# A change to a kernel

A Trainium2 kernel in raw Bass. Each change is traced through the code before it is run; then its result is given, and at the end why.

## The inputs

From the reference program:

~~~python
kernel_name = 'mk_adaln_ffn_d1_seqx_r2_5ca7ce'
_drawn_inputs = setup_inputs
def setup_inputs(seed: int=0):
    np.random.seed(seed)
    _w = jnp.asarray
    def _rec_inputs():
        import jax
        import jax.numpy as jnp
        _rk = jax.random.key(seed)
        x = -7.109e-05 + 0.9999 * jax.random.normal(jax.random.fold_in(_rk, 1), (32, 128, 2048), jnp.float32)
        _lenS = 128 - jax.random.randint(jax.random.fold_in(_rk, 7), (32,), 0, max(1, 128 // 4) + 1, jnp.int32)
        _lenS2 = 128 - jax.random.randint(jax.random.fold_in(_rk, 8), (32,), 0, max(1, 128 // 4) + 1, jnp.int32)
        itok_B_0_30 = jax.random.randint(jax.random.fold_in(_rk, 11), (32,), 0, 31, jnp.int32)
        return (x, itok_B_0_30)
    x, itok_B_0_30 = _rec_inputs()
    def _L0_cond_setup():
        import jax, jax.numpy as jnp
        import numpy as np
        B, C, D, T, S = (64, 128, 128, 2048, 32)
        key = jax.random.key(seed)
        k1, k2, k3 = jax.random.split(key, 3)
        x = jax.random.normal(k1, (B, C, T), dtype=jnp.float32)
        subjects = jax.random.randint(k2, (B,), 0, S, dtype=jnp.int64)
        weights = jax.random.normal(k3, (S, C, D), dtype=jnp.float32) * (1.0 / np.sqrt(C))
        return {'x': x, 'subjects': subjects, 'weights': weights}
    _L0_cond_all = _L0_cond_setup()
    _L0_cond_in = {k: v for k, v in _L0_cond_all.items() if k in ('weights',)}
    del _L0_cond_all
    def _L0_ffn_setup():
        import jax, jax.numpy as jnp
        import numpy as np
        BATCH, TOK, DIM, OUT = (4, 1024, 2048, 2048)
        E, R, TOP_K = (8, 16, 2)
        SCALING = 16.0 / R
        key = jax.random.key(seed)
        ks = jax.random.split(key, 6)
        return {'x': jax.random.normal(ks[0], (BATCH, TOK, DIM), dtype=jnp.float32), 'W_base': jax.random.normal(ks[1], (OUT, DIM), dtype=jnp.float32) / np.sqrt(DIM), 'b_base': jax.random.normal(ks[2], (OUT,), dtype=jnp.float32) * 0.01, 'W_gate': jax.random.normal(ks[3], (E, DIM), dtype=jnp.float32) * 0.01, 'A': jax.random.normal(ks[4], (E, R, DIM), dtype=jnp.float32) / np.sqrt(DIM), 'B': jax.random.normal(ks[5], (OUT, OUT // OUT * R * 0 + R), dtype=jnp.float32)[None].repeat(E, 0) * 0.0 + jax.random.normal(ks[5], (E, OUT, R), dtype=jnp.float32) * 0.02}
    _L0_ffn_all = _L0_ffn_setup()
    _L0_ffn_in = {k: v for k, v in _L0_ffn_all.items() if k in ('W_base', 'b_base', 'W_gate', 'A', 'B')}
    del _L0_ffn_all
    return {'x': x, 'itok_B_0_30': itok_B_0_30, 'L0_cond_weights': _L0_cond_in['weights'], 'L0_ffn_W_base': _L0_ffn_in['W_base'], 'L0_ffn_b_base': _L0_ffn_in['b_base'], 'L0_ffn_W_gate': _L0_ffn_in['W_gate'], 'L0_ffn_A': _L0_ffn_in['A'], 'L0_ffn_B': _L0_ffn_in['B']}
def setup_inputs(seed=0):
    import zlib
    import numpy as np
    out = dict(_drawn_inputs(seed))
    spreads = {}
    factors = {'L0_ffn_b_base': 8.0}
    for name, (base, spread) in spreads.items():
        noise = np.random.default_rng([zlib.crc32(name.encode()), seed]).standard_normal(out[name].shape)
        drawn = base * np.exp(spread * noise) if base else spread * noise
        out[name] = jnp.asarray(drawn.astype(out[name].dtype))
    for name, factor in factors.items():
        out[name] = (out[name] * factor).astype(out[name].dtype)
    return out
~~~

## The kernel

This version passes the check below. Parts that the changes do not touch are left out, as marked.

~~~python
from contextlib import ExitStack
import concourse.bass as bass
from concourse import mybir
P = 128
NB = 32
T = 2048
O = 2048
NP = NB // 2
KH = T // 2
C4 = 4
Q = C4 * P
NSTEP = 2 * NP
# ... lines 13 to 15 left out
NU = 8
# ... lines 17 to 33 left out
NPROD = 7
A11, S1, A12, S2, A22, S4, S3 = range(NPROD)
B11, T1, B21, T2, T4, B22, T3 = range(NPROD)
# ... lines 37 to 40 left out
def adaln_ffn_kernel(nc, x, idx, w_cond, w_base, b_base, w_gate, a_lora, b_lora, out):
# ... lines 42 to 45 left out
    wt_dram = nc.dram_tensor("wt_scratch", [NPROD, 2, P, 2, C4, Q], F16, kind="Internal").ap()
    inv_dram = nc.dram_tensor("inv_scratch", [P, O], BF16, kind="Internal").ap()
    with ExitStack() as ctx:
# ... lines 49 to 54 left out
        TT = sb("TT", [P, NPROD, 2, 2, C4, Q], F16)
# ... lines 56 to 75 left out
        pieces = late_words[:, 0:1344].bitcast(F16).rearrange("p (i q n) -> p i q n", i=NPIECE, q=NPROD)
# ... lines 77 to 101 left out
        agb_pow2 = sb("agb_pow2", [P, 1])
        agb_rpow2 = sb("agb_rpow2", [P, 1])
        b_scale = sb("b_scale", [P, 1])
        top1 = sb("top1", [P, 2, 1])
        shifted = sb("shifted", [P, 2, E])
        exps = sb("exps", [P, 2, E])
        exp_sum = sb("exp_sum", [P, 2, 1])
        found = sb("found", [P, 2, E])
        first = sb("first", [P, 2, 1])
        pick1 = sb("pick1", [P, 2, E])
        rest = sb("rest", [P, 2, E])
        rest_max = sb("rest_max", [P, 2, 1])
        pick2 = sb("pick2", [P, 2, E])
        top_p = sb("top_p", [P, 2, E])
        top_sum = sb("top_sum", [P, 2, 1])
        rtop = sb("rtop", [P, 2, 1])
        route = sb("route", [P, 2, E])
        hw_max = sb("hw_max", [P, 2, 1])
        hw_clamped = sb("hw_clamped", [P, 2, 1])
        hw_pow2 = sb("hw_pow2", [P, 2, 1])
        hw_rpow2 = sb("hw_rpow2", [P, 2, 1])
        hw_inv = sb("hw_inv", [P, 2])
        BX = [bank("bank_x0"), bank("bank_x1")]
        BY = [bank("bank_y0"), bank("bank_y1")]
        BZ = bank("bank_z")
        BD = bank("bank_d")
# ... lines 128 to 136 stand in the diff
        xp_rows = XP[:, :, :, :].rearrange("p a b n -> p (a b n)").bitcast(F32).rearrange("p (s n) -> p s n", s=2)
        af_rows = AF[:, :, :].rearrange("p (s t) n -> p s (t n)", t=2)
        early_rows = [xr_rows[:, 1, :], xr_rows[:, 2, :], bias[:, 0:KH], bias[:, KH:2 * KH]]
        def rows_of(g, i):
            if g < NU // 2:
                return early_rows[(2 * g + i) % 4]
            return (X, af_rows, xp_rows, af_rows)[g - NU // 2][:, i, :]
        slot_rows = SO[:, :, :, :, :].rearrange("p s a c n -> p s (a c n)").bitcast(F32)
        def c12_of(g):
            return slot_rows[:, 7, :] if g >= NU // 2 else PC[:, 0, :]
        def t_full(g, q):
            if g >= NU // 2:
                return {T1: slot_rows[:, 8, :], T3: late_words[:, 784:1296], T2: XR[:, 4, :], T4: XR[:, 5, :]}[q]
            return {T1: PC[:, 1, :], T3: PC[:, 2, :], T2: TM[:, 0, :], T4: TM[:, 1, :]}[q]
        WINDOWS = []
        for g in range(NU):
            WINDOWS += [(g, (0, 1, 2, 3))] if g == WHOLE else [(g, (0, 1)), (g, (2, 3))]
        SAVED = (B11, B22, B21, T1, T3, T2, T4)
        full = [AF[:, 2 * i:2 * i + 2, :].rearrange("p a n -> p (a n)") for i in range(2)]
        def window_of(n):
            return WINDOWS[n - 1] if 0 < n <= len(WINDOWS) else (None, ())
        def window_ahead(n):
            return WINDOWS[n] if n < len(WINDOWS) else (None, ())
        def halves(row, chunks):
            return row.rearrange("p (a n) -> p a n", a=2)[:, :, chunks[0] * P:(chunks[-1] + 1) * P]
        def n_window(g, c):
            return 1 + [i for i, (unit, chunks) in enumerate(WINDOWS) if unit == g and c in chunks][0]
        late = [TT[:, q, 1, :, :, :].rearrange("p s c n -> p (s c n)") for q in range(NPROD)]
# ... lines 165 to 206 left out
        t_in = [[sem(f"t{i}_{q}_in") for q in range(NPROD)] for i in range(2)]
# ... lines 208 to 227 left out
        p_copied = sem("p_copied")
        t_done = sem("t_done")
# ... lines 230 to 248 left out
        w_lo = sem("w_lo")
        w_sum = sem("w_sum")
        w_sum_hi = sem("w_sum_hi")
        w_sum_lo = sem("w_sum_lo")
# ... lines 253 to 257 left out
        a_copied = sem("a_copied")
# ... lines 259 to 281 left out
        def slot(n, q):
            return (NPROD * n + q) % SLOTS
        def n_prod(n, s, q):
            return 2 * NPROD * n + NPROD * s + q + 1
        P1_COPY, P5_COPY, U2_COPY, P4_COPY = range(4)
        def n_copy(n, s, i):
            return 4 * (2 * n + s) + i + 1
        C11, C12, C21, C22 = range(4)
        def n_tile(n, s, c):
            return 4 * (2 * n + s) + c + 1
        def n_s(n, q):
            return NPROD * n + q + 1
# ... lines 294 to 306 left out
        H0_PIECE = piece(NU - 1, C4 - 2, 1)
# ... lines 308 to 310 left out
        def _(sp):
# ... lines 312 to 320 left out
            def load_rows(g):
                k, u = g // NU, g % NU
                s, r = u // 4, u % 4
                for i in range(2):
                    o = s * KH + i * Q + r * P
                    at = (2 * g + i) % 4 + 4 * (g // (NU // 2))
# ... lines 327 to 355 left out
            def store_tile(m):
                n, j = m // 8, m % 8
                p, k = pair(n)
                i, o = tile_of(j)
                if k == 1 and j < 4:
                    sp.wait_ge(d_added, 8 * (n - NP) + j + 1)
                else:
                    sp.wait_ge(r_added, m + 1)
                dst = part_dram if k == 0 else out
                sp.dma_start(dst[2 * p + i, :, o:o + Q], XR[:, xr_slot(m), :]).then_inc(xr_out[xr_slot(m)], 16)
            sp.dma_start(idx_sb[:, :], idx.rearrange("(a b) -> a b", a=1)).then_inc(idx_in, 16)
            load_rows(0)
            sp.wait_ge(idx_in, 16)
            load_x(0)
            sp.dma_start(b_staged.rearrange("p (e n) -> p e n", e=E), b_rows).then_inc(b_in, 16)
            load_rows(1)
            sp.dma_start(a_staged, a_rows).then_inc(a_in, 16)
            sp.dma_start(g_staged, w_gate).then_inc(g_in, 16)
            for g in range(2, NU // 2):
                sp.wait_ge(w_tr, 4 * (g - 1))
                load_rows(g)
            sp.wait_ge(xp_lo, 2)
            load_rows(4)
            for m in range(2):
                load_tile(m)
            sp.wait_ge(w_tr, 4 * (NU // 2))
            sp.dma_start(bias, b_base.rearrange("(a o) -> a o", a=1).to_broadcast([P, O])).then_inc(bias_in, 16)
            for m in range(2, 4):
                load_tile(m)
            sp.wait_ge(s_lo, NPROD)
            load_rows(5)
            sp.wait_ge(b_lo, 1)
            sp.dma_start(bt_dram, BT_first).then_inc(bt_out, 16)
            sp.wait_ge(f_lo, 2)
            sp.dma_start(ft_dram, FT_second.rearrange("p f s n -> p (f s n)")).then_inc(ft_out, 16)
            sp.wait_ge(w_tr, 4 * 5)
# ... lines 392 to 405 stand in the diff
                sp.wait_ge(xr_out[xr_slot(m)], xr_turn(m))
                load_tile(m + NXR)
            sp.wait_ge(xp_lo, 4)
            load_x(2)
            for n in range(NSTEP):
                p, k = pair(n)
                g, chunks = window_of(n)
                if n == NP - 1:
                    sp.wait_ge(h_done, NP)
                    sp.wait_ge(ft_out, 16)
                    sp.dma_start(FT[:, :, :, :].rearrange("p f s n -> p (f s n)"), ft_dram).then_inc(ft_in, 16)
                if chunks:
                    if chunks[0] == 0:
                        store_inv(g)
                    store_piece(g, chunks[0], 0)
                    store_piece(g, chunks[0], 1)
                    store_piece(g, chunks[1], 0)
                    if len(chunks) > 2:
                        store_piece(g, chunks[1], 1)
                for j in range(4 if n == 0 else 0, 8):
                    m = 8 * n + j
                    store_tile(m)
                    if len(chunks) == 2 and j == 0:
                        store_piece(g, chunks[1], 1)
                    if n == NP - 1 and j == 0:
                        sp.wait_ge(bg_out[H0_PIECE], piece_turn(NU - 1, C4 - 2, 1))
# ... lines 432 to 453 left out
                    if n == NP - 1 and j == 3:
                        sp.wait_ge(bg_inv_out, 16 * NU)
# ... lines 456 to 464 left out
        def _(pool):
# ... lines 466 to 477 left out
            def w_lower(g):
                u = g % NU
                for i, q in enumerate((T1, T3, T2, T4)):
                    pool.wait_ge(w_sum_hi, 4 * g + i + 1)
                    nc.gpsimd.tensor_tensor(t_dst(q, u, 1), quads(t_full(g, q)), t_dst(q, u, 0),
                                            ALU.subtract).then_inc(w_sum_lo, 1)
# ... lines 484 to 499 left out
                nc.gpsimd.tensor_tensor(dst[:, 2, 1, :].rearrange("p (c n) -> p c n", n=HW), F21[k],
                                        dst[:, 2, 0, :].rearrange("p (c n) -> p c n", n=HW),
                                        ALU.subtract).then_inc(f_lo, 1)
            def add_r(m):
                n, j = m // 8, m % 8
                if n >= NP:
                    if j >= 4:
                        pool.wait_ge(d_added, 8 * (n - NP) + j + 1)
                    else:
                        pool.wait_ge(xr_in[xr_slot(m)], xr_turn(m))
                pool.wait_ge(r_ready, m + 1)
                nc.gpsimd.tensor_tensor(XR[:, xr_slot(m), :], XR[:, xr_slot(m), :], TM[:, m % 2, :],
                                        ALU.add).then_inc(r_added, 1)
            pool.wait_ge(b_in, 16)
            for k in range(4):
                part = nc.gpsimd.tensor_copy(
                    b_columns[:, k * Q:(k + 1) * Q].rearrange("p (j e r) -> p e j r", j=NJ // 4, e=E),
                    b_staged.rearrange("p (e j r) -> p e j r", e=E, j=NJ)[:, :, k * (NJ // 4):(k + 1) * (NJ // 4), :])
            part.then_inc(b_reordered, 1)
            for g in range(4):
                w_lower(g)
            pool.wait_ge(a_copied, 4)
            pool.wait_ge(f_full, 2)
            for k in range(2):
                ins = nc.gpsimd.tensor_tensor(F21[k], F12[k][:, C4:2 * C4, :], F12[k][:, 0:C4, :], ALU.subtract)
            ins.then_inc(f_sum, 1)
# ... lines 526 to 543 stand in the diff
                    g, chunks = window_of(n)
                    for c in chunks[1:3]:
                        add_up(g, c)
                    add_bias(8 * n + begin)
                    for j in range(begin, 8):
                        if j < 7:
                            add_bias(8 * n + j + 1)
                        add_r(8 * n + j)
                        if j == 0 and len(chunks) > 2:
                            add_up(g, chunks[3])
                else:
                    for j in range(8):
                        add_r(8 * n + j)
        @block.scalar
        def _(act):
            def split_x_hi(n, i):
                if i == 0:
                    act.wait_ge(x_scaled, n + 1)
                    g, chunks = window_of(n - 1)
                    if chunks:
                        act.wait_ge(bg_tr, n_chunk(g, chunks[-1]))
                    if n == 1:
                        act.wait_ge(w_tr, 4 * 7)
                else:
                    act.wait_ge(xs_added, n + 1)
                nc.scalar.activation(XP[:, 0, i, :], X[:, i, :], ACT.Copy, scale=xw_scale[:, i:i + 1])
                nc.scalar.activation(WCP[:, 0, i, :], WC[:, i, :], ACT.Copy,
                                     scale=xw_scale[:, 2 + i:3 + i]).then_inc(xp_hi, 1)
            def copy_a(n, u):
                act.wait_ge(cond_done, 4 * n + u + 1)
                if n > 0 and u == 0:
                    act.wait_ge(s_lo, NPROD * n)
                if n == 1 and u == 0:
                    act.wait_ge(w_tr, 4 * NU)
# ... lines 578 to 582 left out
            def s_upper(n, q):
                m = NPROD * n + q
                if n == 1 and q == S1:
                    act.wait_ge(w_sum_lo, 4 * (NU - 1) + 1)
                if m >= SLOTS:
                    before = m - SLOTS
                    act.wait_ge(prod_done, n_prod(before // NPROD, 1, before % NPROD))
                if q == S2:
                    act.wait_ge(s_sums, 3 * n + 1)
                elif q == S4:
                    act.wait_ge(s_sums, 3 * n + 2)
                elif q == S3:
# ... lines 595 to 598 left out
            def copy_p(n, s, i):
                par = n % 2
                src, q, at, row = ((BX[s], 0, 0, 0), (BY[1], 1, 1, 1), (BX[s], 3, 0, 0), (BZ, 4, 2, 1))[i]
                act.wait_ge(prod_done, n_prod(n, s, q))
                before = 2 * n + s - 1
                if i == P1_COPY and before >= 0:
                    act.wait_ge(t_done, n_tile(before // 2, before % 2, C12))
                elif i == U2_COPY:
                    act.wait_ge(t_done, n_tile(n, s, C11))
                elif i == P5_COPY and before >= 0:
                    act.wait_ge(t_done, n_tile(before // 2, before % 2, C22))
                elif i == P4_COPY and before >= 0:
                    act.wait_ge(t_done, n_tile(before // 2, before % 2, C21))
                nc.scalar.activation(PC[:, at, :], src[:, :], ACT.Copy,
                                     scale=y_inv[:, par, row:row + 1]).then_inc(p_copied, 1)
            def sum_rows(g):
                k, u = g // NU, g % NU
                for i in range(2):
                    at = (2 * g + i) % 4 + 4 * (g // (NU // 2))
                    act.wait_ge(stage_in[at], 16 * (g % (NU // 2) // 2 + 1))
                    junk_at = ((B22, B11) if g >= NU // 2 else (B11, T1))[i]
# ... lines 620 to 623 left out
            def w_upper_first(g):
                k, u = g // NU, g % NU
# ... lines 626 to 634 left out
            def upper(g, i, q):
                act.wait_ge(w_tr, 4 * g + i + 1)
                nc.scalar.activation(t_dst(q, g % NU, 0), quads(bank_of(g, i)[:, :]), ACT.Copy).then_inc(w_first, 1)
            def w_upper_rest(g):
                upper(g, 2, B22)
                upper(g, 3, B21)
                for i, q in enumerate((T1, T3, T2, T4)):
                    act.wait_ge(w_sum, 4 * g + i + 1)
                    if g == NU // 2:
                        if q in (T1, T3):
                            act.wait_ge(f_lo, i + 1)
                        elif q == T2:
# ... lines 647 to 649 left out
                    nc.scalar.activation(t_dst(q, g % NU, 0), quads(t_full(g, q)), ACT.Copy).then_inc(w_sum_hi, 1)
# ... lines 651 to 653 left out
            def sum_rows_ahead(g):
                if g == 0:
                    act.wait_ge(w_sum_lo, 4 * NU)
# ... lines 657 to 672 left out
            def copy_inv_ahead(g):
# ... lines 674 to 676 left out
                nc.scalar.copy(inv_piece, BD[:, 0:2 * P]).then_inc(bg_inv, 1)
            def copy_chunk(g, c):
# ... lines 679 to 681 left out
                else:
                    act.wait_ge(s_lo, NPROD * (n_window(g, c) + 1))
                nc.scalar.activation(full[c % 2][:, 0:Q], BD[:, :], ACT.Copy).then_inc(bg_copied, 1)
            def upper_chunk(g, c):
# ... lines 686 to 693 left out
                nc.scalar.activation(pieces[:, at, :, :], full[c % 2][:, P:8 * P].rearrange("p (q n) -> p q n", q=NPROD),
                                     ACT.Copy).then_inc(bg_hi, 1)
            def load_weights(s, q):
                act.wait_ge(prod_done, n_prod(NP - 1, s, q))
                if s == 1 and q == 0:
                    for part in range(2):
                        act.wait_ge(bg_out[piece(NU - 1, C4 - 1, part)], piece_turn(NU - 1, C4 - 1, part))
                    act.wait_ge(bg_out[piece(NU - 1, C4 - 2, 1)], piece_turn(NU - 1, C4 - 2, 1))
# ... lines 702 to 711 left out
            def copy_features(j):
                act.wait_ge(a_tr, j + 1)
                nc.scalar.activation(F12[j // 2][:, j % 2 * C4:(j % 2 + 1) * C4, 0:ER], quads(BZ[:, :]),
                                     ACT.Copy).then_inc(a_copied, 1)
# ... lines 716 to 735 left out
            lift_s(0, U_S1, S1)
            copy_features(3)
            act.wait_ge(b_copied, 4)
            nc.scalar.activation(BT_first[:, 0:O], b_transposed, ACT.Abs,
                                 accum_out=agb_sum[:, 2:3]).then_inc(agb_sums, 1)
            w_upper(3)
            lift_s(0, U_A12, A12)
            s_upper(0, S2)
            lift_s(0, U_A22, A22)
            sum_rows(4)
            act.wait_ge(g_tr, 1)
            for k in range(2):
                nc.scalar.activation(F12[k][:, :, ER:HW],
                                     BC[:, k * 8 * E:(k + 1) * 8 * E].rearrange("p (c n) -> p c n", c=8),
                                     ACT.Copy).then_inc(f_full, 1)
            act.wait_ge(agb_spread, 2)
            nc.scalar.copy(inv_b[:, :], BD[:, 0:ER]).then_inc(agb_inv, 1)
            s_upper(0, S4)
            s_upper(0, S3)
            nc.scalar.activation(BT_first[:, 0:O], b_transposed, ACT.Copy, scale=b_scale[:, 0:1]).then_inc(b_hi, 1)
            act.wait_ge(f_sum, 1)
            act.wait_ge(cond_done, 4)
            split_f_hi(0, FT[:, :, :, :])
            copy_p(0, 0, P1_COPY)
            split_f_hi(1, FT_second)
            w_upper_first(4)
# ... lines 762 to 769 stand in the diff
            sum_rows(7)
            w_upper(6)
            w_upper_first(7)
# ... lines 773 to 778 stand in the diff
            lift_s(1, U_S1, S1)
            copy_p(0, 1, U2_COPY)
            lift_s(1, U_A12, A12)
            s_upper(1, S2)
            lift_s(1, U_A22, A22)
            sum_rows_ahead(0)
            copy_p(0, 1, P4_COPY)
            scale_rows_ahead(*window_ahead(0))
            s_upper(1, S4)
            s_upper(1, S3)
            for n in range(1, NSTEP):
                more = n + 1 < NSTEP
                g, chunks = window_of(n)
                whole = len(chunks) > 2
                fresh = n == NP - 1
                def paced(s, q):
                    if fresh:
                        load_weights(s, q)
                if chunks and chunks[0] == 0:
                    copy_inv_ahead(g)
                copy_p(n, 0, P1_COPY)
                if n == NP:
                    load_weights(1, 3)
                if n >= NP:
                    act.wait_ge(shifted_ready, n - NP + 1)
                    nc.scalar.activation(exps[:, :, :], shifted[:, :, :], ACT.Exp).then_inc(exps_ready, 1)
# ... lines 805 to 809 left out
                copy_p(n, 0, P5_COPY)
# ... lines 811 to 816 left out
                copy_p(n, 0, U2_COPY)
# ... lines 818 to 820 left out
                if n >= NP:
                    act.wait_ge(hwT_filled, n - NP + 1)
                    nc.scalar.activation(hwT[:, 0, :], BD[:, 0:2 * P], ACT.Copy).then_inc(hwT_hi, 1)
# ... lines 824 to 830 left out
                copy_p(n, 0, P4_COPY)
# ... lines 832 to 839 left out
                if n < NP:
                    lift_s(n + 1, U_S1, S1)
                    paced(0, 4)
                    copy_p(n, 1, P1_COPY)
# ... lines 844 to 847 left out
                    copy_p(n, 1, P5_COPY)
# ... lines 849 to 851 left out
                    copy_p(n, 1, U2_COPY)
                    paced(1, 1)
                    s_upper(n + 1, S3)
                else:
                    copy_p(n, 1, P1_COPY)
                    if more:
                        lift_s(n + 1, U_S1, S1)
                    copy_p(n, 1, P5_COPY)
# ... lines 860 to 863 left out
                    copy_p(n, 1, U2_COPY)
# ... lines 865 to 870 left out
                elif chunks:
                    scale_rows_ahead(g, chunks)
                copy_p(n, 1, P4_COPY)
# ... lines 874 to 877 left out
        def _(dve):
# ... lines 879 to 894 left out
            def find_top(n):
                dve.wait_ge(amax_tr, n + 1)
                link(nc.vector.tensor_reduce(amax_top[:, :], BC[0:4, 0:P], AX_X, ALU.max))
                power_of_two(top_pow2[:, :], amax_top[:, :], top_clamped[:, :])
                if n > 0:
                    dve.wait_ge(amax_spread, n)
                nc.vector.tensor_scalar(top_diag[:, :], ident[0:4, 0:4], top_pow2[:, :], None,
                                        ALU.mult).then_inc(amax_top_ready, 1)
# ... lines 903 to 930 left out
            def finish(n, s, c):
                m = 8 * n + 4 * s + c
                src, at, q, copy, op = ((BY[0], 0, 2, P1_COPY, ALU.add), (BY[1], 0, 5, U2_COPY, ALU.add),
                                        (BX[s], 2, 6, P4_COPY, ALU.subtract), (BX[s], 1, 6, P5_COPY, ALU.add))[c]
                _, o = tile_of(m % 8)
                dve.wait_ge(prod_done, n_prod(n, s, q))
                if n == NP and c == C11:
                    dve.wait_ge(inv_in[s], 16)
                dve.wait_ge(p_copied, n_copy(n, s, copy))
                if m >= 2:
                    dve.wait_ge(r_added, m - 1)
                nc.vector.scalar_tensor_tensor(out=TM[:, m % 2, :], in0=src[:, :],
                                               scalar=y_inv[:, n % 2, c // 2:c // 2 + 1],
                                               in1=PC[:, at, :], op0=ALU.mult, op1=op).then_inc(t_done, 1)
                dve.wait_ge(t_done, m + 1)
                nc.vector.tensor_tensor(TM[:, m % 2, :], TM[:, m % 2, :], inv_w[:, o:o + Q],
                                        ALU.mult).then_inc(r_ready, 1)
# ... lines 948 to 1012 left out
            def split_hwT_lo(n):
                dve.wait_ge(hwT_hi, n - NP + 1)
                nc.vector.scalar_tensor_tensor(out=hwT[:, 1, :], in0=BD[:, 0:2 * P], scalar=1.0, in1=hwT[:, 0, :],
                                               op0=ALU.mult, op1=ALU.subtract).then_inc(hwT_ready, 1)
            def add_delta(n, j):
# ... lines 1018 to 1024 left out
                nc.vector.scalar_tensor_tensor(out=XR[:, xr_slot(m), :], in0=(BD, BH)[j % 2][:, :],
# ... lines 1026 to 1041 left out
            def lower(g, q, src):
                nc.vector.scalar_tensor_tensor(out=t_dst(q, g, 1), in0=quads(src[:, :]), scalar=1.0,
                                               in1=t_dst(q, g, 0), op0=ALU.mult, op1=ALU.subtract).then_inc(w_lo, 1)
# ... lines 1045 to 1047 left out
            def w_first_sum(g):
                q11 = bank_of(g, 1)
                dve.wait_ge(w_first, 4 * g + 2)
                if g > 0:
                    dve.wait_ge(w_sum_lo, 4 * g - 3)
                nc.vector.tensor_tensor(t_full(g, T1), c12_of(g), q11[:, :], ALU.subtract).then_inc(w_sum, 1)
                lower(g, B11, q11)
            def w_other_sums(g):
                q22, q21 = [bank_of(g, i) for i in (2, 3)]
                dve.wait_ge(w_first, 4 * g + 3)
                if g > 0:
                    dve.wait_ge(w_sum_lo, 4 * g - 2)
                nc.vector.tensor_tensor(t_full(g, T3), q22[:, :], c12_of(g), ALU.subtract).then_inc(w_sum, 1)
                if g > 0:
                    dve.wait_ge(w_sum_lo, 4 * g - 1)
# ... lines 1063 to 1066 left out
                if g > 0:
                    dve.wait_ge(w_sum_lo, 4 * g)
# ... lines 1069 to 1091 left out
            def lower_chunk(g, c):
# ... lines 1093 to 1098 left out
                nc.vector.tensor_tensor(pieces[:, at, :, :], full[c % 2][:, P:8 * P].rearrange("p (q n) -> p q n", q=NPROD),
# ... lines 1100 to 1105 left out
            def copy_b(j):
                dve.wait_ge(b_tr, j + 1)
                nc.vector.tensor_copy(
                    b_transposed.rearrange("q (k p j) -> q j k p", k=4, j=NJ)[:, C4 * j:C4 * (j + 1), :, :],
                    quads(BD[:, :]).rearrange("q c (k p) -> q c k p", k=4)).then_inc(b_copied, 1)
            w_scales(0)
            find_maxima(0)
            find_top(0)
# ... lines 1114 to 1128 left out
                                    ALU.mult, ALU.mult).then_inc(g_scaled, 1)
            copy_b(1)
            w_scales(2)
            w_sums_and_lower(1)
            copy_b(2)
            s_lower(0, A11)
            w_scales(3)
            w_sums_and_lower(2)
            copy_b(3)
            s_lower(0, S1)
            sum_s2(0)
            w_sums_and_lower(3)
            agb_scales(2)
            nc.vector.tensor_scalar(b_scale[:, :], agb_rpow2[:, :], TOP, None, ALU.mult)
            nc.vector.tensor_scalar(agb_diag_inv[:, 0:P], ident[:, :], agb_pow2[:, :], 1.0 / TOP,
                                    ALU.mult, ALU.mult).then_inc(agb_diag, 1)
            s_lower(0, A12)
            s_lower(0, S2)
            sum_s4_s3(0)
            s_lower(0, A22)
            s_lower(0, S4)
            s_lower(0, S3)
            w_scales(4)
            dve.wait_ge(b_hi, 1)
            nc.vector.scalar_tensor_tensor(out=BT_first[:, O:2 * O], in0=b_transposed, scalar=b_scale[:, :],
                                           in1=BT_first[:, 0:O], op0=ALU.mult, op1=ALU.subtract).then_inc(b_lo, 1)
# ... lines 1155 to 1178 stand in the diff
            s_lower(1, S1)
            sum_s2(1)
            s_lower(1, A12)
            s_lower(1, S2)
            sum_s4_s3(1)
            s_lower(1, A22)
            finish(0, 1, C12)
            scales_ahead(0)
            s_lower(1, S4)
            s_lower(1, S3)
            find_maxima(2)
            finish(0, 1, C21)
            finish(0, 1, C22)
            for n in range(1, NSTEP):
                more, second = n + 1 < NSTEP, n >= NP
                g, chunks = window_of(n)
                whole = len(chunks) > 2
                ahead, ahead_chunks = window_ahead(n)
                if chunks:
                    add_up_first(g, chunks[0])
                features(n)
                if more:
                    find_top(n + 1)
                if second:
                    route_tokens(n)
                    weigh_features(n)
# ... lines 1205 to 1208 left out
                finish(n, 0, C11)
# ... lines 1210 to 1220 left out
                finish(n, 0, C12)
# ... lines 1222 to 1225 left out
                finish(n, 0, C21)
                finish(n, 0, C22)
# ... lines 1228 to 1231 left out
                if not second:
# ... lines 1233 to 1236 left out
                    finish(n, 1, C11)
# ... lines 1238 to 1242 left out
                else:
# ... lines 1244 to 1249 left out
                    finish(n, 1, C11)
# ... lines 1251 to 1261 left out
                    scales_ahead(ahead)
                if n + 2 < NSTEP:
                    find_maxima(n + 2)
                finish(n, 1, C12)
                if second:
                    add_delta(n, 6)
                    add_delta(n, 7)
                finish(n, 1, C21)
                finish(n, 1, C22)
        @block.tensor
        def _(pe):
            def three(dst, lhs, rhs, start, stop, chained=False):
                nc.tensor.matmul(dst, lhs[0], rhs[0], start=start, stop=False, skip_group_check=chained)
                nc.tensor.matmul(dst, lhs[0], rhs[1], start=False, stop=False, skip_group_check=chained)
                return nc.tensor.matmul(dst, lhs[1], rhs[0], start=False, stop=stop, skip_group_check=chained)
            def spread(g):
                pe.wait_ge(w_diag, g + 1)
                if g > 0:
                    pe.wait_ge(w_inv, g)
                for i in range(2):
                    mm = nc.tensor.matmul(BH[:, i * P:(i + 1) * P], ones[:, :], diag_inv[:, i, :], start=True, stop=True)
                mm.then_inc(w_spread, 1)
            def w_quad(g, i):
                def consumed(unit, what):
                    if what == 0:
                        pe.wait_ge(w_first, 4 * unit + 1)
# ... lines 1288 to 1305 stand in the diff
                    mm = nc.tensor.matmul(bank_of(g, i)[:, c * P:(c + 1) * P],
                                          rows[:, half * Q + c * P:half * Q + (c + 1) * P],
                                          diag[g % 2][:, block_of, :], start=True, stop=True)
                mm.then_inc(w_tr, 1)
            def w_quads(g):
                spread(g)
                for i in range(4):
                    w_quad(g, i)
            def cond(n, u):
                i, half = ((0, 0), (1, 0), (0, 1), (1, 1))[u]
                pe.wait_ge(xp_lo, 2 * n + 1 + i)
                if n > 0 or u > 0:
                    pe.wait_ge(af_copied, 4 * n + u)
                for c in range(C4):
                    ts = slice(half * Q + c * P, half * Q + (c + 1) * P)
                    mm = three(BC[:, c * P:(c + 1) * P], [XP[:, s, i, ts] for s in range(2)],
                               [WCP[:, s, i, :] for s in range(2)], True, True)
                mm.then_inc(cond_done, 1)
            def product(n, s, q):
                before = 2 * n + s - 1
                if s == 0:
                    pe.wait_ge(s_lo, n_s(n, q))
                if n == 0:
                    unit = NU // 2 * (s + 1) - 1
                    if q == 0:
                        pe.wait_ge(w_lo, 3 * unit + 1)
# ... lines 1332 to 1337 stand in the diff
                        pe.wait_ge(w_sum_lo, 4 * unit + 4)
                if n == NP:
                    pe.wait_ge(t_in[s][q], 16)
                if q == 0 and n > 0:
                    pe.wait_ge(t_done, n_tile(n - 1, s, C22))
                elif q == 1 and before >= 0:
                    pe.wait_ge(t_done, n_tile(before // 2, before % 2, C12))
                elif q == 2 and before >= 0:
                    pe.wait_ge(t_done, n_tile(before // 2, before % 2, C11))
                elif q == 3:
                    pe.wait_ge(p_copied, n_copy(n, s, P1_COPY))
                elif q == 4 and before >= 0:
                    pe.wait_ge(p_copied, n_copy(before // 2, before % 2, P4_COPY))
                elif q == 5:
                    pe.wait_ge(p_copied, n_copy(n, s, P5_COPY))
                elif q == 6:
                    pe.wait_ge(p_copied, n_copy(n, s, U2_COPY))
                dst = (BX[s], BY[1], BY[0], BX[s], BZ, BY[1], BX[s])[q]
                opens = q in (0, 1, 2, 4)
                for c in range(C4):
                    mm = three(dst[:, :], [SO[:, slot(n, q), part, c, :] for part in range(2)],
                               [TT[:, q, s, part, c, :] for part in range(2)],
                               opens and c == 0, c == C4 - 1, q not in (2, 4))
                mm.then_inc(prod_done, 1)
            def cond_after(n):
                if n < NP:
# ... lines 1364 to 1370 left out
            def spread_maxima(n):
                pe.wait_ge(amax_top_ready, n + 1)
                nc.tensor.matmul(BC[:, P:P + 4], ones[0:4, :], top_diag[:, :],
                                 start=True, stop=True).then_inc(amax_spread, 1)
# ... lines 1375 to 1389 left out
            def spread_ahead(g):
                pe.wait_ge(bg_diag, g + 1)
                for i in range(2):
                    mm = nc.tensor.matmul(BD[:, i * P:(i + 1) * P], ones[:, :], diag_inv[:, i, :], start=True, stop=True)
                mm.then_inc(bg_spread, 1)
            def turn_chunk(g, c):
# ... lines 1396 to 1400 left out
                for i, (block_of, half) in enumerate(((1, 0), (0, 0), (1, 1), (0, 1))):
                    mm = nc.tensor.transpose(BD[:, i * P:(i + 1) * P],
                                             xp_rows[:, block_of, half * Q + c * P:half * Q + (c + 1) * P], ident[:, :])
                mm.then_inc(bg_tr, 1)
            def transpose_hw(n):
# ... lines 1406 to 1408 left out
                for i in range(2):
                    mm = nc.tensor.transpose(BD[:, i * P:(i + 1) * P], hw[:, i, :], ident[:, :])
                mm.then_inc(hwT_filled, 1)
            def delta(n, j):
# ... lines 1413 to 1417 left out
                elif j == 1:
# ... lines 1419 to 1421 left out
                three((BD, BH)[j % 2][:, :], [hwT[:, part, i * P:(i + 1) * P] for part in range(2)],
                      [BT[:, part, o:o + Q] for part in range(2)], True, True).then_inc(delta_done, 1)
            pe.wait_ge(consts, E + 2)
            def transpose_a(j):
                if j > 0:
                    pe.wait_ge(a_copied, j)
# ... lines 1428 to 1431 left out
            def transpose_b(j):
# ... lines 1433 to 1436 left out
                for c in range(C4):
                    mm = nc.tensor.transpose(BD[:, c * P:(c + 1) * P],
                                             b_columns[:, (C4 * j + c) * P:(C4 * j + c + 1) * P], ident[:, :])
                mm.then_inc(b_tr, 1)
            w_quads(0)
            transpose_maxima(0)
            spread_maxima(0)
            transpose_b(0)
            w_quads(1)
# ... lines 1446 to 1449 left out
            nc.tensor.matmul(BC[:, P:P + E], ones[0:E, :], agb_diag_inv[0:E, P:P + E],
                             start=True, stop=True).then_inc(agb_spread, 1)
            transpose_a(0)
            pe.wait_ge(agb_inv, 1)
            cond(0, U_A11)
            transpose_b(2)
            transpose_a(1)
            w_quads(2)
            transpose_b(3)
            transpose_a(2)
            cond(0, U_S1)
            transpose_a(3)
            w_quads(3)
            cond(0, U_A12)
            product(0, 0, 0)
            cond(0, U_A22)
            pe.wait_ge(g_scaled, 1)
            pe.wait_ge(af_copied, 4)
            for c in range(16):
                mm = nc.tensor.transpose(BC[:, c * E:(c + 1) * E], g_staged[:, c * P:(c + 1) * P], ident[0:E, 0:E])
            mm.then_inc(g_tr, 1)
            pe.wait_ge(agb_diag, 3)
            pe.wait_ge(b_copied, 4)
            nc.tensor.matmul(BD[:, 0:P], ones[:, :], agb_diag_inv[:, 0:P], start=True, stop=True).then_inc(agb_spread, 1)
            product(0, 0, 1)
# ... lines 1475 to 1502 stand in the diff
            for q in range(NPROD):
                product(0, 1, q)
                if 0 < q < 5:
                    cond(1, (None, U_A11, U_S1, U_A12, U_A22)[q])
            spread_ahead(0)
            for n in range(1, NSTEP):
                more, second = n + 1 < NSTEP, n >= NP
                g, chunks = window_of(n)
                ahead, ahead_chunks = window_ahead(n)
                product(n, 0, 0)
                if chunks:
                    turn_chunk(g, chunks[0])
                make_features(n)
                if more:
                    transpose_maxima(n + 1)
                if chunks:
                    turn_chunk(g, chunks[1])
                for q in range(1, NPROD):
                    product(n, 0, q)
                    if len(chunks) > 2 and q < 3:
                        turn_chunk(g, chunks[q + 1])
                    if q == 2 and more:
                        spread_maxima(n + 1)
                    if q == 4 and second:
                        transpose_hw(n)
# ... lines 1528 to 1531 left out
                for q in range(NPROD):
                    product(n, 1, q)
# ... lines 1534 to 1562 left out
~~~

## The check

Each version is built for the chip and then run in the instruction-level simulator with its race detector on. The run must end, and the outputs must be finite and agree with the reference within bounds. A version can fail by a data race, a semaphore race, a deadlock, NaN or inf, wrong values, a read of memory that it has not written, or a refusal by the build. The simulator fills memory that was never written with NaN and refuses most reads of bytes that still belong to an earlier tile.

## Change 1, to the kernel above

~~~diff
--- before.py
+++ after.py
@@ -128,9 +128,7 @@
         BC = bank("bank_c")
         BH = bank("bank_h")
         def bank_of(g, i):
-            if g == NU // 2:
-                return (BX[1], BD)[i % 2]
-            if g > NU // 2:
+            if g >= NU // 2:
                 return (BX[1], BD, BZ, BY[0])[i]
             return (BX[0], BX[1], BY[0], BY[1])[i]
         xr_rows = XR[:, :, :].rearrange("p (s t) n -> p s (t n)", t=2)
@@ -392,14 +390,13 @@
             load_x(1)
             sp.wait_ge(ft_out, 16)
             load_rows(6)
-            store_tile(0)
             sp.wait_ge(w_tr, 4 * 6)
             load_rows(7)
-            for m in range(1, 4):
-                store_tile(m)
             sp.wait_ge(w_sum_lo, 4 * NU)
             load_tile(4)
             load_tile(5)
+            for m in range(4):
+                store_tile(m)
             sp.wait_ge(h_ready, 1)
             sp.dma_start(h_dram[0], h[:, :, :].rearrange("p b n -> p (b n)")).then_inc(h_out, 16)
             for m in range(3):
@@ -526,18 +523,16 @@
             split_f_lo(0, FT[:, :, :, :])
             split_f_lo(1, FT_second)
             pool.wait_ge(bias_in, 16)
+            w_lower(4)
             add_bias(0)
+            w_lower(5)
             add_bias(1)
-            w_lower(4)
-            add_r(0)
+            w_lower(6)
             add_bias(2)
-            w_lower(5)
-            add_r(1)
             add_bias(3)
-            w_lower(6)
-            add_r(2)
-            add_r(3)
             w_lower(7)
+            for m in range(4):
+                add_r(m)
             for n in range(NSTEP):
                 if n < NP:
                     begin = 4 if n == 0 else 0
@@ -762,8 +757,6 @@
             copy_p(0, 0, P5_COPY)
             sum_rows(5)
             w_upper_rest(4)
-            copy_p(0, 0, U2_COPY)
-            copy_p(0, 0, P4_COPY)
             w_upper_first(5)
             sum_rows(6)
             w_upper_rest(5)
@@ -773,6 +766,8 @@
             split_x_hi(1, 0)
             split_x_hi(1, 1)
             w_upper_rest(7)
+            copy_p(0, 0, U2_COPY)
+            copy_p(0, 0, P4_COPY)
             copy_p(0, 1, P1_COPY)
             copy_p(0, 1, P5_COPY)
             lift_s(1, U_A11, A11)
@@ -1155,24 +1150,24 @@
             w_first_sum(4)
             w_scales(5)
             w_other_sums(4)
-            dve.wait_ge(w_sum_lo, 4 * (NU // 2))
-            finish(0, 0, C11)
             w_first_sum(5)
             find_maxima(1)
             w_scales(6)
             w_other_sums(5)
-            finish(0, 0, C12)
+            find_top(1)
             w_first_sum(6)
             w_scales(7)
             w_other_sums(6)
-            find_top(1)
-            finish(0, 0, C21)
-            finish(0, 0, C22)
             w_first_sum(7)
             scale_x(1)
             w_other_sums(7)
+            dve.wait_ge(w_sum_lo, 4 * (NU // 2))
+            finish(0, 0, C11)
             split_x_lo(1, 0)
             split_x_lo(1, 1)
+            finish(0, 0, C12)
+            finish(0, 0, C21)
+            finish(0, 0, C22)
             features(0)
             finish(0, 1, C11)
             s_lower(1, A11)
@@ -1288,18 +1283,12 @@
                     else:
                         pe.wait_ge(w_lo, 3 * unit + what)
                 late_unit = NU // 2
-                if 0 < g < late_unit or g > late_unit + 1:
+                if g > 0 and g != late_unit:
                     consumed(g - 1, i)
                 elif g == late_unit and i == 1:
                     pe.wait_ge(agb_inv, 2)
-                elif g == late_unit and i >= 2:
-                    consumed(g, i - 2)
-                elif g == late_unit + 1 and i < 2:
-                    consumed(g - 1, i + 2)
-                elif g == late_unit + 1 and i == 2:
-                    pe.wait_ge(p_copied, n_copy(0, 0, P4_COPY))
-                elif g == late_unit + 1 and i == 3:
-                    pe.wait_ge(t_done, n_tile(0, 0, C11))
+                elif g == late_unit and i == 2:
+                    pe.wait_ge(a_copied, 4)
                 block_of, half = ((1, 0), (0, 0), (1, 1), (0, 1))[i]
                 rows = rows_of(g, block_of)
                 for c in range(C4):
@@ -1332,6 +1321,8 @@
                     elif q == 1:
                         pe.wait_ge(w_lo, 3 * unit + 3)
                         pe.wait_ge(w_sum_lo, 4 * unit + 1)
+                    elif q == 2:
+                        pe.wait_ge(w_lo, 3 * NU)
                     elif q == 3:
                         pe.wait_ge(w_sum_lo, 4 * unit + 3)
                     elif q == 4:
@@ -1475,28 +1466,16 @@
             spread(4)
             w_quad(4, 0)
             w_quad(4, 1)
-            product(0, 0, 2)
             w_quad(4, 2)
             w_quad(4, 3)
-            product(0, 0, 3)
-            pe.wait_ge(a_copied, 4)
-            product(0, 0, 4)
-            spread(5)
-            w_quad(5, 0)
-            w_quad(5, 1)
-            product(0, 0, 5)
-            w_quad(5, 2)
-            w_quad(5, 3)
-            spread(6)
-            w_quad(6, 0)
-            w_quad(6, 1)
-            product(0, 0, 6)
-            w_quad(6, 2)
-            w_quad(6, 3)
+            w_quads(5)
             pe.wait_ge(f_full, 2)
             transpose_maxima(1)
+            w_quads(6)
+            spread_maxima(1)
             w_quads(7)
-            spread_maxima(1)
+            for q in range(2, NPROD):
+                product(0, 0, q)
             pe.wait_ge(f_lo, 1)
             pe.wait_ge(w_inv, NU)
             make_features(0)
~~~

### Trace

1. The hunks in order.
 - `bank_of`: unit 4 now takes four banks, `(BX[1], BD, BZ, BY[0])`, like units 5 to 7.
 - SP: `store_tile(0..3)` move behind `load_tile(4)`, `load_tile(5)` (XR, `w_sum_lo`, `r_added`).
 - Pool: `w_lower(4..7)` alternate with `add_bias(0..3)`; `add_r(0..3)` follow.
 - ACT: `copy_p(0,0,U2_COPY)` and `P4_COPY` move behind `w_upper_rest(7)` (PC, `p_copied`).
 - DVE: `finish(0,0,*)` move behind `w_other_sums(7)`; `find_top(1)` moves ahead of `w_first_sum(6)`.
 - PE `w_quad`: new waits for units 4 and 5. PE `product`: q == 2 at n == 0 waits `w_lo` 24. PE order: products 2 to 6 of (0,0) follow `w_quads(7)`.

2. Banks of unit 4. i=0 writes BX[1] with no wait of its own. Is unit 3's `bank_of(3,1)` = BX[1] still being read? `product(0,0,0)` comes earlier on PE and waits `w_lo` 3*3+1 = 10, which is `lower(3, B11, q11)`; the T1 sum that reads q11 stands before it on DVE, and ACT's upper is waited for by `w_first`. TensorE matmuls start in program order, so BX[1] is free. i=1 writes BD and waits `agb_inv` 2, ACT's `inv_b` copy out of BD. That wait is kept.

3. i=2 writes BZ, where `transpose_a` puts its transposes. `copy_features` reads `BZ` and increments `a_copied` once per j, so 4 is the last read. The new branch `g == late_unit and i == 2: pe.wait_ge(a_copied, 4)` covers it, and that wait also replaces the one removed before `product(0,0,4)`.

4. i=3 writes BY[0] with no wait. For unit 3, BY[0] is bank 2 (q22). `product(0,0,1)` is issued just before `spread(4)` and waits `w_lo` 3*3+3 = 12, all of unit 3's lowers. The last sums of `w_other_sums` are in lines left out, but units 1 to 3 reuse the same banks on this very count through `consumed`, and DVE is strict FIFO. BY[0] is covered.

5. Unit 5 on: `if g > 0 and g != late_unit: consumed(g - 1, i)`. At g=5 the four waits are `w_first` 17 and `w_lo` 13, 14, 15. Units 4 and 5 share the same bank for the same i, so the mapping i to i is right. At g=7 they are `w_first` 25 and `w_lo` 19, 20, 21.

6. Products and open groups. q=0 opened BX[0] and q=1 opened BY[1]; q=3 and q=6 add to BX[0], q=5 adds to BY[1]. Does a weight quad between them clear their bits? Units 4 to 7 touch BX[1], BD, BZ, BY[0] only, and `spread` uses BH; the maxima use BC. The Trainium skill's PSUM page says that a `first_mm` clears only its own bank, so the partial sums survive.

7. q=2 opens BY[0], last used by unit 7's i=3. The new wait is `w_lo` 3*NU = 24, all lowers of unit 7. q=4 opens BZ, unit 7's i=2, covered by the same 24 in PE order. `product(0,1,0)` writes BX[1], with `w_lo` 3*7+1 = 22, also met. The new `elif q == 2` stands in the n == 0 chain without displacing q 0, 1, 3 or 4; the bank waits in the second chain still run.

8. Can `w_lo` 24 be reached before product 2? DVE reaches `w_other_sums(7)` with no `finish` ahead of it. It needs `w_first` 31 from ACT's `upper(7, 2, B22)`, and ACT has no `copy_p` U2 ahead of that. It also needs `w_sum_lo` 26, 27, 28 at most, which is Pool's `w_lower(6)`, with only `add_bias(0..2)` between; their tiles come from SP's `load_tile(0..3)` issued before these stages. No product is in the chain.

9. `find_top(1)` waits `amax_tr` 2. PE issues `transpose_maxima(1)` after `w_quads(5)` and `f_full` 2. `find_maxima(1)` stands after `w_first_sum(5)`; X comes from `load_x(1)`, released at `w_tr` 20. `w_other_sums(5)` precedes `find_top(1)`, so `w_quads(6)` has its releases. `w_scales(6)` also precedes it, giving `spread(6)` its `w_diag` 7. `spread_maxima(1)` follows `w_quads(6)`, before `w_quads(7)`; unit 7's scales on DVE come after `find_top(1)`, which PE does not need past. `scale_x(1)` follows. No circle. Writing BC after `f_full` 2 follows ACT's read of the g transposes.

10. ACT's `split_x_hi(1,0)` needs `x_scaled` 2 and `w_tr` 28; `scale_x(1)` lies after `w_first_sum(7)`, whose ACT part `w_upper_first(7)` is earlier. `split_x_hi(1,1)` needs `xs_added` 2, whose increment is left out; its order against `scale_x(1)`, `w_other_sums(7)` and `split_x_lo` is unaltered, since only `finish` calls moved around it.

11. ACT's U2 copy waits `prod_done` 4 and `t_done` 1. DVE's C11 waits `prod_done` 3, `p_copied` 1 (P1, done early) and `w_sum_lo` 16. Product 6 then waits `p_copied` 3. After C11, DVE runs `split_x_lo(1,*)`, fed by ACT's earlier splits. C12 needs U2 and product 5 (`p_copied` 2, P5 done early). C21 waits `p_copied` 4, product 6 and `r_added` 1; Pool has reached `add_r(0)` after `w_lower(7)`. Copies still run P1, P5, U2, P4, so the counts 1 to 4 hold their meaning.

12. Is TM or PC still unit 3's scratch? T2 and T4 of the early units use `TM`; `w_sum_lo` 16 precedes C11's write. U2 overwrites `PC[:, 0, :]` only after C11 read it. P4 writes `PC[:, 2, :]`, T3's early row, long after `w_sum_lo` 28.

13. SP. `load_rows(7)` waits `w_tr` 24, the last PE read of unit 5's `af_rows`; unit 5's row sums precede its diag. Dropping `store_tile(0)` ahead removes no wait needed there. `load_tile(4)` and `load_tile(5)` write XR[4] and XR[5], the late T2 and T4 rows, after `w_sum_lo` 32. The stores wait `r_added` 1 to 4, and none of those needs tile 4 or 5. Then `h_ready` 1 comes from `features(0)`, after C22, which needs `r_added` 2. Tile 6 waits for `xr_out` of slot 0, issued by then.

14. Pool: `add_bias(2)` and `add_bias(3)` run before `add_r(0)` on other XR slots. `add_r(m)` follows `add_bias(m)` on the same partitions; the wait between them is in `add_bias`, among the lines left out.

15. Forecast: the riskiest new access is unit 4's unguarded write of BY[0], closed by `pe.wait_ge(w_lo, 3 * unit + 3)` in `product(0,0,1)`; next is product 2 into BY[0], closed by `pe.wait_ge(w_lo, 3 * NU)`. The slot, bank and wait counts agree and no circle was found. The version should pass; the remaining risk lies in the left-out lines.

Verdict before the run: it passes the check (chance of passing: 88 in 100).

### Result

The version passed the check. It also gave the right result on a Trainium2 chip.

## Why change 1 passed

A near version deadlocked:

~~~text
DeadlockException: Deadlock detected!
simulate(): machine quiescent with 15 timeline(s) still parked — deadlock:
  Core 0: ACT waits for SP, SP waits for PL, PL waits for ACT.
  Core 0: ACT is stuck at I-3780 (Activation, kernel.py:616): stage6_in (Sem109) is 16 and must be >= 32. SP I-148 (DMACopy, kernel.py:325) would add 16, but comes 1 instruction after I-146, where SP is stuck.
  Core 0: SP is stuck at I-146 (DMACopy, kernel.py:363): r_added (Sem187) is 0 and must be >= 1. PL I-2441 (TensorTensor, kernel.py:509) would add 1, but comes 12 in
~~~

From that version to this one:

~~~diff
--- before.py
+++ after.py
@@ -391,12 +391,11 @@
             sp.wait_ge(ft_out, 16)
             load_rows(6)
-            store_tile(0)
             sp.wait_ge(w_tr, 4 * 6)
             load_rows(7)
-            for m in range(1, 4):
-                store_tile(m)
             sp.wait_ge(w_sum_lo, 4 * NU)
             load_tile(4)
             load_tile(5)
+            for m in range(4):
+                store_tile(m)
             sp.wait_ge(h_ready, 1)
             sp.dma_start(h_dram[0], h[:, :, :].rearrange("p b n -> p (b n)")).then_inc(h_out, 16)
~~~

The weakest place is SP's queue, because the change puts `add_r(0)` behind `w_lower(7)` on Pool and `finish(0, 0, C11)` behind `w_other_sums(7)` on DVE. `w_lower(7)` waits for `w_sum_hi` counts that ACT gives only after `sum_rows(7)`. For g = 7, i = 0, `at` is 14 % 4 + 4 = 6 and the count is 16 * (3 // 2 + 1) = 32, so ACT needs the stage-6 row of `load_rows(7)`.

The near version kept `store_tile(0)` ahead of `load_rows(7)`. Its message shows the circle: SP sits at I-146 on `r_added >= 1`, the load I-148 that would take `stage6_in` from 16 to 32 stands behind it, ACT is stuck on that 32, and Pool waits for ACT. The Pool semaphore is cut off in the message; it is likely `w_sum_hi` in `w_lower(6)`, since `sum_rows(7)` precedes `w_upper(6)`.

Here `load_rows(7)` waits only `w_tr` 24, and the loop `for m in range(4): store_tile(m)` follows it, so the circle has no link. The kernel before the change could store early because `add_r(0)` followed `w_lower(4)` and C11 followed `w_other_sums(4)`. The rule comes from the code: a queue's wait blocks all that stands behind it on that queue.

The trace in hindsight. The forecast was right. Step 13 came nearest: it found that `load_rows(7)` waits `w_tr` 24 and that the stores need neither tile 4 nor tile 5. It treated the move of `store_tile(0)` only as a wait lost, and never asked what the old place would have blocked, so the link from `load_rows(7)` to `add_r(0)` is missing.

Step 8 is false in "only `add_bias(0..2)` between": `add_bias(0)` and `add_bias(1)` alone precede `w_lower(6)`. Its "No product is in the chain" holds for products 2 to 6 only: ACT's P1 and P5 copies of (0,0) stand ahead of `upper(7, 2, B22)` and wait for products 0 and 1, which PE issues before `spread(4)`. Step 4 is false in "on this very count": BY[0] is released by `consumed(unit, 2)`, `w_lo` 3 * unit + 2, 11 for unit 3; the 12 that `product(0,0,1)` waits covers it.

Steps 4, 10, 13 and 14 lean on left-out lines. The pass settles, for the runs made, their doubts about order.

To carry over. When a change moves a producer late on one engine, look at each queue that waits for it and check that nothing standing behind that wait feeds the producer, here a row load behind a tile store on SP.
